# A change to a kernel

A Trainium2 kernel in raw Bass. Each change is traced through the code before it is run; then its result is given, and at the end why.

## The inputs

From the reference program:

~~~python
kernel_name = 'mk_flamingo_gated_d1_seqx_r4_9c292c'
~~~

The reference program's inputs, by name, type and shape:

~~~text
x: float32 [16, 128, 256]
ctx_1024: float32 [16, 128, 256]
mask_BxS2_bk0: bool [16, 128]
g_xattn: float32 [1]
g_ffn: float32 [1]
L0_xattn_Wq: float32 [256, 256]
L0_xattn_bq: float32 [256]
L0_xattn_Wk: float32 [256, 256]
L0_xattn_bk: float32 [256]
L0_xattn_Wo: float32 [256, 256]
L0_xattn_bo: float32 [256]
L0_ffn_weights: float32 [256, 256]
L0_ffn_scale: float32 [256]
L0_ffn_bias: float32 [256]
~~~

## The kernel

This version passes the check below. Parts that the changes do not touch are left out, as marked.

~~~python
from contextlib import ExitStack
import concourse.bass as bass
from concourse import mybir
ALU = mybir.AluOpType
ACT = mybir.ActivationFunctionType
AX = mybir.AxisListType
F32 = mybir.dt.float32
F32R = mybir.dt.float32r
U8 = mybir.dt.uint8
P = 128
EPS = 1e-5
CLIP = 100.0
MASKED = 3.0e38
CEILING = 1.5e38
def gated_xattn_ffn(nc, x, ctx, mask, g_xattn, g_ffn, wq, bq, wk, bk, wo, bo, w_ffn, scale_ffn, bias_ffn, out):
    B, S, D = x.shape
    assert S == P and ctx.shape[1] == P
    DC = D // P
    GB = 2
    G = B // GB
    T = GB * P
    L = G - 1
    x_rows = x.rearrange("b s d -> s b d")
    ctx_rows = ctx.rearrange("b s d -> s b d")
    out_rows = out.rearrange("b s d -> s b d")
    with ExitStack() as stack:
        def sb(name, shape, dt=F32):
            return stack.enter_context(nc.sbuf_tensor(name, shape, dt))
        def sem(name):
            return stack.enter_context(nc.semaphore(name))
        def bank(name):
            return stack.enter_context(nc.psum_tensor(name, [P, 512], F32))
# ... lines 33 to 38 left out
        ps_wT = by_chunk(f_bank)
        ps_wqk = [s[:, 0:D] for s in s_banks]
        ps_K0 = [ps_K[:, 0], f_bank[:, 0:T]]
# ... lines 42 to 44 left out
        ps_S = [s[:, 0:P] for s in s_banks]
        ps_PT = [s[:, P:2 * P] for s in s_banks]
        x_sb, ctx_sb = sb("x_sb", [P, B, D]), sb("ctx_sb", [P, B, D])
        xb_sb, x1_sb, out_sb = sb("xb_sb", [P, B, D]), sb("x1_sb", [P, B, D]), sb("out_sb", [P, B, D])
        xn = sb("xn", [P, B, D])
        mask_u8, mask_add = sb("mask_u8", [P, B, P], U8), sb("mask_add", [P, B, P])
        bn_x, bn_1 = sb("bn_x", [P, B, 6]), sb("bn_1", [P, B, 6])
        mv_x, mv_1 = sb("mv_x", [P, B, 2]), sb("mv_1", [P, B, 2])
        ve_x, ve_1 = sb("ve_x", [P, B]), sb("ve_1", [P, B])
        mr_x, nmr_x = sb("mr_x", [P, B]), sb("nmr_x", [P, B])
        rstd_x, rstd_1 = sb("rstd_x", [P, B]), sb("rstd_1", [P, B])
        smin, psum_p, recip_p = sb("smin", [P, B]), sb("psum_p", [P, B]), sb("recip_p", [P, B])
        xT = sb("xT", [P, 2, DC, T])
        cT_hi, cT_lo = sb("cT_hi", [P, 2, DC, T], F32R), sb("cT_lo", [P, 2, DC, T], F32R)
        K_sb = sb("K_sb", [P, 2, DC, T])
# ... lines 60 to 62 left out
        y_scaled, y_biased, y_clip = (sb(n, [P, 2, GB, D]) for n in ("y_scaled", "y_biased", "y_clip"))
        wq_sb, wk_sb, wo_sb = sb("wq_sb", [P, DC, D]), sb("wk_sb", [P, DC, D]), sb("wo_sb", [P, DC, D])
        wq_neg = sb("wq_neg", [P, DC, D])
        w_sb, w_sign2, w_mid = sb("w_sb", [P, DC, D]), sb("w_sign2", [P, DC, D]), sb("w_mid", [P, DC, D])
        wqk_hi, wqk_lo = sb("wqk_hi", [P, DC, D], F32R), sb("wqk_lo", [P, DC, D], F32R)
        woT_hi, woT_lo = sb("woT_hi", [P, DC, D], F32R), sb("woT_lo", [P, DC, D], F32R)
        wT, wT_scaled = sb("wT", [P, DC, D], F32R), sb("wT_scaled", [P, DC, D])
        wq_sum, wq_off, w_sum, w_mean = (sb(n, [P, DC]) for n in ("wq_sum", "wq_off", "w_sum", "w_mean"))
# ... lines 71 to 76 left out
        lim_pos, lim = sb("lim_pos", [P, 1]), sb("lim", [P, 2])
# ... lines 78 to 83 left out
        gates_loaded, bo_loaded, scale_loaded, bias_loaded, mask_loaded, stored = (
            sem(n) for n in ("gates_loaded", "bo_loaded", "scale_loaded", "bias_loaded", "mask_loaded", "stored"))
# ... lines 86 to 91 left out
        ps_wqk_ready, wqk_hi_ready, wqk_lo_ready, ps_u_ready, u_ready = (
            sem(n) for n in ("ps_wqk_ready", "wqk_hi_ready", "wqk_lo_ready", "ps_u_ready", "u_ready"))
        wT_scaled_ready = sem("wT_scaled_ready")
        ve_first_done, rstd_first_done, xn_first_done, ve_last_done = (
            sem(n) for n in ("ve_first_done", "rstd_first_done", "xn_first_done", "ve_last_done"))
        ps_K0_ready, zeros_ready, ones_ready, ps_gates_ready = (
            sem(n) for n in ("ps_K0_ready", "zeros_ready", "ones_ready", "ps_gates_ready"))
        ps_woT_ready, woT_hi_ready, woT_lo_ready = (sem(n) for n in ("ps_woT_ready", "woT_hi_ready", "woT_lo_ready"))
        sign2_ready, w_sum_ready, w_mean_ready, w_mid_ready, ps_wT_ready, wT_ready = (
            sem(n) for n in ("sign2_ready", "w_sum_ready", "w_mean_ready", "w_mid_ready", "ps_wT_ready", "wT_ready"))
        xT_prod, cT_prod, K_prod, Z_prod, S_prod, PT_prod, O_prod, x1T_prod, F_prod = (
            sem(n) for n in ("xT_prod", "cT_prod", "K_prod", "Z_prod", "S_prod", "PT_prod", "O_prod", "x1T_prod", "F_prod"))
        bn_x_done, mv_x_done, ve_x_done, rstd_x_done, mr_x_done, nmr_x_done, xn_done, xb_done = (
            sem(n) for n in ("bn_x_done", "mv_x_done", "ve_x_done", "rstd_x_done", "mr_x_done", "nmr_x_done", "xn_done",
                             "xb_done"))
        bn_1_done, mv_1_done, ve_1_done, rstd_1_done = (
            sem(n) for n in ("bn_1_done", "mv_1_done", "ve_1_done", "rstd_1_done"))
        xT_done, cT_hi_done, cT_lo_done, K_done, Z_done = (
            sem(n) for n in ("xT_done", "cT_hi_done", "cT_lo_done", "K_done", "Z_done"))
        t_done, p_done, PT_done, recip_done, x1_done = (
            sem(n) for n in ("t_done", "p_done", "PT_done", "recip_done", "x1_done"))
        x1T_hi_done, x1T_lo_done, scaled_done, biased_done, clip_done, out_done, pool_clip_done, pool_out_done = (
            sem(n) for n in ("x1T_hi_done", "x1T_lo_done", "scaled_done", "biased_done", "clip_done", "out_done",
                             "pool_clip_done", "pool_out_done"))
        last_biased_done = sem("last_biased_done")
        rows = lambda g: slice(g * GB, (g + 1) * GB)
        block = stack.enter_context(nc.Block())
        @block.sync
        def _(sp):
            def load_x(g):
                sp.dma_start(x_sb[:, rows(g), :], x_rows[:, rows(g), :]).then_inc(x_loaded[g], 16)
            def load_ctx(g):
                sp.dma_start(ctx_sb[:, rows(g), :], ctx_rows[:, rows(g), :]).then_inc(ctx_loaded[g], 16)
            sp.dma_start(wq_sb[:], wq.rearrange("(c p) d -> p c d", p=P)).then_inc(wq_loaded, 16)
            sp.dma_start(wk_sb[:], wk.rearrange("(c p) d -> p c d", p=P)).then_inc(wk_loaded, 16)
            load_x(0)
            load_ctx(0)
            sp.dma_start(wo_sb[:], wo.rearrange("(c p) d -> p c d", p=P)).then_inc(wo_loaded, 16)
            sp.dma_start(mask_u8[:], mask.rearrange("(o b) k -> o b k", o=1).to_broadcast([P, B, P])
                         ).then_inc(mask_loaded, 16)
            for k, v in enumerate((g_xattn, g_ffn)):
                sp.dma_start(gate_row[:, k:k + 1], v.rearrange("(o d) -> o d", o=1)).then_inc(gates_loaded, 16)
            load_x(1)
            load_ctx(1)
            load_x(2)
            sp.dma_start(bo_sb[:], bo.rearrange("(o d) -> o d", o=1).to_broadcast([P, D])).then_inc(bo_loaded, 16)
            sp.dma_start(w_sb[:], w_ffn.rearrange("(c p) d -> p c d", p=P)).then_inc(w_loaded, 16)
            load_ctx(2)
            sp.dma_start(scale_sb[:], scale_ffn.rearrange("(o d) -> o d", o=1).to_broadcast([P, D])
                         ).then_inc(scale_loaded, 16)
            sp.dma_start(bias_sb[:, 0, :], bias_ffn.rearrange("(o d) -> o d", o=1).to_broadcast([P, D])
                         ).then_inc(bias_loaded, 16)
            for g in range(3, G):
                load_x(g)
                load_ctx(g)
            for g in range(L):
                if g == L - 2:
                    sp.wait_ge(pool_out_done, GB)
                else:
                    sp.wait_ge(out_done, g + 1 if g < L - 2 else g)
                sp.dma_start(out_rows[:, rows(g), :], out_sb[:, rows(g), :]).then_inc(stored, 16)
            for b in range(GB):
                sp.wait_ge(out_done, L - 1 + b + 1)
                sp.dma_start(out_rows[:, L * GB + b, :], out_sb[:, L * GB + b, :]).then_inc(stored, 16)
            sp.wait_ge(stored, 16 * (G + 1))
        @block.scalar
        def _(act):
            for k, v in enumerate((bq, bk)):
                act.dma_start(vec_rows[k * DC:(k + 1) * DC, :], v.rearrange("(c p) -> c p", p=P)).then_inc(vecs_loaded, 16)
            def evict_cT_hi(g):
                act.wait_ge(cT_prod, g + 1)
                nc.scalar.copy(cT_hi[:, g % 2], ps_cT).then_inc(cT_hi_done, 1)
            def normalise_x(g):
                act.wait_ge(nmr_x_done, g)
                for b in range(GB):
                    r = g * GB + b
                    nc.scalar.activation(xn[:, r], x_sb[:, r], ACT.Identity, scale=rstd_x[:, r:r + 1],
                                         bias=nmr_x[:, r:r + 1]).then_inc(xn_done, 1)
            def evict_xT(g):
                act.wait_ge(xT_prod, g + 1)
                nc.scalar.copy(xT[:, g % 2], ps_xT).then_inc(xT_done, 1)
            def evict_K(g):
                act.wait_ge(K_prod, g)
                for m in range(DC):
                    nc.scalar.activation(K_sb[:, g % 2, m], ps_K[:, m], ACT.Identity, bias=u_col[:, m:m + 1]
                                         ).then_inc(K_done, 1)
            def evict_Z(g):
                act.wait_ge(Z_prod, g + 1)
                nc.scalar.copy(Z_sb[:, g % 2], ps_Z).then_inc(Z_done, 1)
            def exp(g, b):
                r = g * GB + b
                act.wait_ge(t_done, r + 1)
                nc.scalar.activation(p_sb[:, g % 2, b], t_sb[:, g % 2, b], ACT.Exp, scale=-1.0,
                                     bias=smin[:, r:r + 1], accum_out=psum_p[:, r:r + 1]).then_inc(p_done, 1)
            def evict_PT(g):
                for b in range(GB):
                    act.wait_ge(PT_prod, GB * g + b + 1)
                    nc.scalar.copy(PT_sb[:, g % 2, b], ps_PT[b]).then_inc(PT_done, 1)
            def evict_x1T_hi(g):
                act.wait_ge(x1T_prod, g + 1)
                nc.scalar.copy(x1T_hi[:, g % 2], ps_xT).then_inc(x1T_hi_done, 1)
            act.wait_ge(ps_wqk_ready, 1)
            nc.scalar.copy(wqk_hi[:, 0], ps_wqk[0]).then_inc(wqk_hi_ready, 1)
            act.wait_ge(ps_wqk_ready, DC)
            nc.scalar.copy(wqk_hi[:, 1], ps_wqk[1]).then_inc(wqk_hi_ready, 1)
            evict_cT_hi(0)
            act.wait_ge(u_ready, 1)
            act.wait_ge(ps_K0_ready, 1)
            nc.scalar.activation(K_sb[:, 0, 0], ps_K0[0], ACT.Identity, bias=u_col[:, 0:1]).then_inc(K_done, 1)
            act.wait_ge(ps_gates_ready, 1)
            nc.scalar.activation(tanh_g[:], ps_gates, ACT.Tanh).then_inc(tanh_ready, 1)
            act.wait_ge(ps_woT_ready, 1)
            act.wait_ge(tanh_ready, 1)
            nc.scalar.activation(woT_hi[:], by_chunk(z_bank), ACT.Identity, scale=tanh_g[:, 0:1]).then_inc(woT_hi_ready, 1)
            act.wait_ge(ps_K0_ready, DC)
            nc.scalar.activation(K_sb[:, 0, 1], ps_K0[1], ACT.Identity, bias=u_col[:, 1:2]).then_inc(K_done, 1)
            evict_cT_hi(1)
            exp(0, 0)
            exp(0, 1)
            evict_Z(0)
            evict_PT(0)
            evict_xT(1)
            normalise_x(2)
            for i in range(1, L):
                evict_K(i)
                if i == 1:
                    act.wait_ge(w_mean_ready, 1)
                    for c in range(DC):
                        nc.scalar.activation(w_mid[:, c], w_sign2[:, c], ACT.Identity, bias=w_mean[:, c:c + 1]
                                             ).then_inc(w_mid_ready, 1)
                evict_xT(i + 1)
                exp(i, 0)
                evict_x1T_hi(i - 1)
                exp(i, 1)
                if i == 1:
                    act.wait_ge(ps_wT_ready, 1)
                    nc.scalar.copy(wT[:], ps_wT).then_inc(wT_ready, 1)
                evict_cT_hi(i + 1)
                if i + 2 < G:
                    normalise_x(i + 2)
                evict_Z(i)
# ... lines 233 to 239 left out
            for b in range(GB):
                act.wait_ge(x1T_prod, L + b + 1)
                nc.scalar.copy(xT[:, 0, :, b * P:(b + 1) * P], last_x1T[b]).then_inc(x1T_hi_done, 1)
        @block.gpsimd
        def _(pool):
            nc.gpsimd.memset(ident[:], 0.0).then_inc(zeroed, 1)
            nc.gpsimd.memset(minus_half[:], -0.5).then_inc(half_ready, 1)
            nc.gpsimd.memset(ones_row[:], 1.0).then_inc(ones_ready, 1)
            pool.wait_ge(zeroed, 1)
            nc.gpsimd.affine_select(out=ident[:], in_=ident[:], compare_op=ALU.not_equal, fill=1.0, base=0,
                                    pattern=[[-1, P]], channel_multiplier=1).then_inc(ident_ready, 1)
            def norm_of_x(g):
                pool.wait_ge(mv_x_done, GB * (g + 1))
                nc.gpsimd.tensor_scalar(ve_x[:, rows(g)], mv_x[:, rows(g), 1], EPS, None, ALU.add).then_inc(ve_x_done, 1)
                pool.wait_ge(ve_x_done, g)
                nc.gpsimd.tensor_tensor(rstd_x[:, rows(g)], ve_x[:, rows(g)], minus_half[:], ALU.pow).then_inc(rstd_x_done, 1)
                pool.wait_ge(rstd_x_done, g)
                nc.gpsimd.tensor_tensor(mr_x[:, rows(g)], mv_x[:, rows(g), 0], rstd_x[:, rows(g)], ALU.mult).then_inc(mr_x_done, 1)
                pool.wait_ge(mr_x_done, g)
                nc.gpsimd.tensor_scalar(nmr_x[:, rows(g)], mr_x[:, rows(g)], -1.0, 1.0, ALU.mult, ALU.add
                                        ).then_inc(nmr_x_done, 1)
            def normalise_x(g):
                pool.wait_ge(nmr_x_done, g)
                for b in range(GB):
                    r = g * GB + b
                    nc.gpsimd.tensor_scalar(xn[:, r], x_sb[:, r], rstd_x[:, r:r + 1], nmr_x[:, r:r + 1],
                                            ALU.mult, ALU.add).then_inc(xn_done, 1)
            def rstd_of_x1(g):
                pool.wait_ge(mv_1_done, GB * (g + 1))
                nc.gpsimd.tensor_scalar(ve_1[:, rows(g)], mv_1[:, rows(g), 1], EPS, None, ALU.add).then_inc(ve_1_done, 1)
                pool.wait_ge(ve_1_done, g + 1)
                nc.gpsimd.tensor_tensor(rstd_1[:, rows(g)], ve_1[:, rows(g)], minus_half[:], ALU.pow).then_inc(rstd_1_done, 1)
            def rstd_of_last_x1(b):
                r = L * GB + b
                pool.wait_ge(ve_last_done, 1)
                nc.gpsimd.tensor_tensor(rstd_1[:, r:r + 1], ve_1[:, r:r + 1], minus_half[:, 0:1], ALU.pow
                                        ).then_inc(rstd_1_done, 1)
            def fold_affine():
                pool.wait_ge(scale_loaded, 16)
                nc.gpsimd.tensor_scalar(scale_g[:], scale_sb[:], tanh_g[:, 1:2], 1.0, ALU.mult, ALU.mult
                                        ).then_inc(affine_ready, 1)
                pool.wait_ge(bias_loaded, 16)
                nc.gpsimd.tensor_scalar(bias_g[:, 0], bias_sb[:, 0], tanh_g[:, 1:2], 1.0, ALU.mult, ALU.mult
                                        ).then_inc(affine_ready, 1)
                nc.gpsimd.tensor_scalar(lim_pos[:], tanh_g[:, 1:2], CLIP, 1.0, ALU.mult, ALU.mult).then_inc(lim_pos_ready, 1)
                pool.wait_ge(lim_pos_ready, 1)
                nc.gpsimd.tensor_scalar(lim[:, 0:1], tanh_g[:, 1:2], -CLIP, lim_pos[:], ALU.mult, ALU.max).then_inc(lim_ready, 1)
                nc.gpsimd.tensor_scalar(lim[:, 1:2], tanh_g[:, 1:2], -CLIP, lim_pos[:], ALU.mult, ALU.min).then_inc(lim_ready, 1)
                pool.wait_ge(affine_ready, 2)
            def clip(g):
                for b in range(GB):
                    pool.wait_ge(biased_done, GB * g + b + 1)
                    nc.gpsimd.tensor_scalar(y_clip[:, g % 2, b], y_biased[:, g % 2, b], lim[:, 0:1], lim[:, 1:2],
                                            ALU.min, ALU.max).then_inc(pool_clip_done, 1)
            def add_x1(g):
                for b in range(GB):
                    pool.wait_ge(pool_clip_done, b + 1)
                    nc.gpsimd.tensor_tensor(out_sb[:, GB * g + b], y_clip[:, g % 2, b], x1_sb[:, GB * g + b], ALU.add
                                            ).then_inc(pool_out_done, 1)
            def scale_weights(c):
                if c == 0:
                    pool.wait_ge(wT_ready, 1)
                nc.gpsimd.tensor_tensor(wT_scaled[:, c], wT[:, c].bitcast(F32), scale_g[:], ALU.mult
                                        ).then_inc(wT_scaled_ready, 1)
            def mask_terms(g):
                nc.gpsimd.tensor_scalar(mask_add[:, rows(g)], mask_u8[:, rows(g)], MASKED, 1.0, ALU.mult, ALU.mult
                                        ).then_inc(mask_ready, 1)
            def add_bo(g):
                for b in range(GB):
                    r = g * GB + b
                    nc.gpsimd.tensor_tensor(xb_sb[:, r], x_sb[:, r], bo_g[:], ALU.add).then_inc(xb_done, 1)
            def add_bias_of(g, b):
                pool.wait_ge(scaled_done, GB * g + b + 1)
                nc.gpsimd.tensor_tensor(y_biased[:, g % 2, b], y_scaled[:, g % 2, b], bias_g[:, 0], ALU.add
                                        ).then_inc(biased_done, 1)
            def add_bias(g):
                for b in range(GB):
                    add_bias_of(g, b)
            pool.wait_ge(half_ready, 1)
            pool.wait_ge(ve_first_done, 1)
            nc.gpsimd.tensor_tensor(rstd_x[:, rows(0)], ve_x[:, rows(0)], minus_half[:], ALU.pow).then_inc(rstd_first_done, 1)
            pool.wait_ge(mask_loaded, 16)
            mask_terms(0)
            norm_of_x(1)
            normalise_x(1)
            pool.wait_ge(tanh_ready, 1)
            pool.wait_ge(bo_loaded, 16)
            nc.gpsimd.tensor_scalar(bo_g[:], bo_sb[:], tanh_g[:, 0:1], 1.0, ALU.mult, ALU.mult).then_inc(bo_g_ready, 1)
            norm_of_x(2)
            pool.wait_ge(bo_g_ready, 1)
            add_bo(0)
            mask_terms(1)
            norm_of_x(3)
            fold_affine()
            for i in range(1, L):
                if i >= 2:
                    add_bias(i - 2)
                    if i + 2 < G:
                        norm_of_x(i + 2)
                if i == 1:
                    rstd_of_x1(0)
                    add_bo(1)
                else:
                    add_bo(i)
                    if i == L - 1:
                        add_bo(L)
                    rstd_of_x1(i - 1)
                mask_terms(i + 1)
                if i in (3, 4):
                    scale_weights(i - 3)
            add_bias(L - 2)
            pool.wait_ge(lim_ready, 2)
            clip(L - 2)
            rstd_of_x1(L - 1)
            add_x1(L - 2)
            add_bias(L - 1)
            clip(L - 1)
            for b in range(GB):
                rstd_of_last_x1(b)
        @block.vector
        def _(dve):
            def stats_x(g):
                dve.wait_ge(x_loaded[g], 16)
                for b in range(GB):
                    nc.vector.bn_stats(bn_x[:, g * GB + b], x_sb[:, g * GB + b]).then_inc(bn_x_done, 1)
                for b in range(GB):
                    dve.wait_ge(bn_x_done, GB * g + b + 1)
                    nc.vector.bn_aggr(mv_x[:, g * GB + b], bn_x[:, g * GB + b]).then_inc(mv_x_done, 1)
            def stats_x1(g):
                for b in range(GB):
                    dve.wait_ge(x1_done, GB * g + b + 1)
                    nc.vector.bn_stats(bn_1[:, g * GB + b], x1_sb[:, g * GB + b]).then_inc(bn_1_done, 1)
                for b in range(GB):
                    dve.wait_ge(bn_1_done, GB * g + b + 1)
                    nc.vector.bn_aggr(mv_1[:, g * GB + b], bn_1[:, g * GB + b]).then_inc(mv_1_done, 1)
            def split_cT(g):
                dve.wait_ge(cT_hi_done, g + 1)
                nc.vector.tensor_tensor(cT_lo[:, g % 2], ps_cT, cT_hi[:, g % 2].bitcast(F32), ALU.subtract
                                        ).then_inc(cT_lo_done, 1)
            def split_x1T(g):
                dve.wait_ge(x1T_hi_done, g + 1)
                nc.vector.tensor_tensor(x1T_lo[:, g % 2], ps_xT, x1T_hi[:, g % 2].bitcast(F32), ALU.subtract
                                        ).then_inc(x1T_lo_done, 1)
            def mask_and_min(g):
                dve.wait_ge(mask_ready, g + 1)
                for b in range(GB):
                    r = g * GB + b
                    dve.wait_ge(S_prod, r + 1)
                    nc.vector.tensor_tensor_reduce(t_sb[:, g % 2, b], ps_S[b], mask_add[:, r], 1.0, CEILING,
                                                   ALU.add, ALU.min, smin[:, r:r + 1]).then_inc(t_done, 1)
            def residual(g):
                dve.wait_ge(p_done, GB * (g + 1))
                nc.vector.reciprocal(recip_p[:, rows(g)], psum_p[:, rows(g)]).then_inc(recip_done, 1)
                dve.wait_ge(recip_done, g + 1)
                dve.wait_ge(xb_done, GB * (g + 1))
                dve.wait_ge(O_prod, g + 1)
                for b in range(GB):
                    r = g * GB + b
                    nc.vector.scalar_tensor_tensor(out=x1_sb[:, r], in0=ps_O[:, b], scalar=recip_p[:, r:r + 1],
                                                   in1=xb_sb[:, r], op0=ALU.mult, op1=ALU.add).then_inc(x1_done, 1)
            def last_x1(b):
                r = L * GB + b
                dve.wait_ge(recip_done, L + b + 1)
                dve.wait_ge(xb_done, r + 1)
                dve.wait_ge(O_prod, L + b + 1)
                nc.vector.scalar_tensor_tensor(out=x1_sb[:, r], in0=last_O[b], scalar=recip_p[:, r:r + 1],
                                               in1=xb_sb[:, r], op0=ALU.mult, op1=ALU.add).then_inc(x1_done, 1)
            def stats_last_x1(b):
                r = L * GB + b
                dve.wait_ge(x1_done, r + 1)
                nc.vector.bn_stats(bn_1[:, r], x1_sb[:, r]).then_inc(bn_1_done, 1)
            def aggregate_last_x1(b):
                r = L * GB + b
                dve.wait_ge(bn_1_done, r + 1)
                nc.vector.bn_aggr(mv_1[:, r], bn_1[:, r]).then_inc(mv_1_done, 1)
            def last_y(b):
                r = L * GB + b
                dve.wait_ge(rstd_1_done, L + b + 1)
                dve.wait_ge(F_prod, G + b + 1)
                nc.vector.scalar_tensor_tensor(out=y_biased[:, L % 2, b], in0=last_F[b], scalar=rstd_1[:, r:r + 1],
                                               in1=bias_g[:, 0], op0=ALU.mult, op1=ALU.add).then_inc(last_biased_done, 1)
            def clip_last(b):
                dve.wait_ge(last_biased_done, b + 1)
                nc.vector.tensor_scalar(y_clip[:, L % 2, b], y_biased[:, L % 2, b], lim[:, 0:1], lim[:, 1:2],
                                        ALU.min, ALU.max).then_inc(clip_done, 1)
            def add_last_x1(b):
                r = L * GB + b
                dve.wait_ge(clip_done, L - 2 + b + 1)
                nc.vector.tensor_tensor(out_sb[:, r], y_clip[:, L % 2, b], x1_sb[:, r], ALU.add).then_inc(out_done, 1)
            def scale_y(g):
                if g == 0:
                    dve.wait_ge(affine_ready, 1)
                dve.wait_ge(rstd_1_done, g + 1)
                dve.wait_ge(F_prod, g + 1)
                for b in range(GB):
                    r = g * GB + b
                    nc.vector.scalar_tensor_tensor(out=y_scaled[:, g % 2, b], in0=ps_F[:, b], scalar=rstd_1[:, r:r + 1],
                                                   in1=scale_g[:], op0=ALU.mult, op1=ALU.mult).then_inc(scaled_done, 1)
            def clip_y(g):
                if g == 0:
                    dve.wait_ge(lim_ready, 2)
                dve.wait_ge(biased_done, GB * (g + 1))
                nc.vector.tensor_scalar(y_clip[:, g % 2], y_biased[:, g % 2], lim[:, 0:1], lim[:, 1:2], ALU.min, ALU.max
                                        ).then_inc(clip_done, 1)
            def add_x1(g):
                dve.wait_ge(clip_done, g + 1)
                nc.vector.tensor_tensor(out_sb[:, rows(g)], y_clip[:, g % 2], x1_sb[:, rows(g)], ALU.add
                                        ).then_inc(out_done, 1)
            nc.vector.memset(zeros[:], 0.0).then_inc(zeros_ready, 1)
            dve.wait_ge(wq_loaded, 16)
            nc.vector.tensor_reduce(wq_sum[:], wq_sb[:], AX.X, ALU.add).then_inc(wq_sum_ready, 1)
            dve.wait_ge(ps_vec_ready, 1)
            nc.vector.tensor_scalar(bq_mean[:], ps_vec[:, 0:DC], 1.0 / D, None, ALU.mult).then_inc(bq_ready, 1)
            nc.vector.tensor_copy(bk_col[:], ps_vec[:, DC:2 * DC]).then_inc(bk_ready, 1)
            dve.wait_ge(bq_ready, 1)
            dve.wait_ge(wq_sum_ready, 1)
            nc.vector.scalar_tensor_tensor(out=wq_off[:], in0=wq_sum[:], scalar=1.0 / D, in1=bq_mean[:],
                                           op0=ALU.mult, op1=ALU.subtract).then_inc(wq_off_ready, 1)
            dve.wait_ge(wq_off_ready, 1)
            for c in range(DC):
                nc.vector.tensor_scalar(wq_neg[:, c], wq_sb[:, c], -1.0, wq_off[:, c:c + 1], ALU.mult, ALU.add
                                        ).then_inc(wq_neg_ready, 1)
            dve.wait_ge(wqk_hi_ready, 1)
            nc.vector.tensor_tensor(wqk_lo[:, 0], ps_wqk[0], wqk_hi[:, 0].bitcast(F32), ALU.subtract
                                    ).then_inc(wqk_lo_ready, 1)
            stats_x(0)
            dve.wait_ge(mv_x_done, GB)
            nc.vector.tensor_scalar(ve_x[:, rows(0)], mv_x[:, rows(0), 1], EPS, None, ALU.add).then_inc(ve_first_done, 1)
            dve.wait_ge(wqk_hi_ready, DC)
            nc.vector.tensor_tensor(wqk_lo[:, 1], ps_wqk[1], wqk_hi[:, 1].bitcast(F32), ALU.subtract
                                    ).then_inc(wqk_lo_ready, 1)
            split_cT(0)
            dve.wait_ge(ps_u_ready, 1)
            nc.vector.tensor_copy(u_col[:], ps_u).then_inc(u_ready, 1)
            dve.wait_ge(rstd_first_done, 1)
            for b in range(GB):
                nc.vector.tensor_scalar(xn[:, b], x_sb[:, b], mv_x[:, b, 0:1], rstd_x[:, b:b + 1], ALU.subtract, ALU.mult
                                        ).then_inc(xn_first_done, 1)
            stats_x(1)
            dve.wait_ge(xT_prod, 1)
            nc.vector.tensor_scalar(xT[:, 0], ps_xT, 1.0, None, ALU.add).then_inc(xT_done, 1)
            dve.wait_ge(woT_hi_ready, 1)
            nc.vector.scalar_tensor_tensor(out=woT_lo[:], in0=by_chunk(z_bank), scalar=tanh_g[:, 0:1],
                                           in1=woT_hi[:].bitcast(F32), op0=ALU.mult, op1=ALU.subtract
                                           ).then_inc(woT_lo_ready, 1)
            stats_x(2)
            mask_and_min(0)
            split_cT(1)
            dve.wait_ge(w_loaded, 16)
            nc.vector.tensor_scalar(w_sign2[:], w_sb[:], 0.0, 2.0, ALU.is_ge, ALU.mult).then_inc(sign2_ready, 1)
            dve.wait_ge(sign2_ready, 1)
            nc.vector.tensor_reduce(w_sum[:], w_sign2[:], AX.X, ALU.add).then_inc(w_sum_ready, 1)
            dve.wait_ge(w_sum_ready, 1)
            nc.vector.tensor_scalar(w_mean[:], w_sum[:], -1.0 / D, None, ALU.mult).then_inc(w_mean_ready, 1)
            stats_x(3)
            for i in range(1, L):
                residual(i - 1)
                mask_and_min(i)
                stats_x1(i - 1)
                split_x1T(i - 1)
                split_cT(i + 1)
                if i >= 2:
                    clip_y(i - 2)
                scale_y(i - 1)
                if 2 <= i < L - 1:
                    add_x1(i - 2)
                if i + 3 < G:
                    stats_x(i + 3)
            residual(L - 1)
            stats_x1(L - 1)
            split_x1T(L - 1)
            add_x1(L - 3)
            mask_and_min(L)
            dve.wait_ge(rstd_1_done, L)
            for b in range(GB):
                r = (L - 1) * GB + b
                dve.wait_ge(F_prod, L + b)
                nc.vector.scalar_tensor_tensor(out=y_scaled[:, (L - 1) % 2, b], in0=F_before_last[b],
                                               scalar=rstd_1[:, r:r + 1], in1=scale_g[:], op0=ALU.mult, op1=ALU.mult
                                               ).then_inc(scaled_done, 1)
            for b in range(GB):
                r = L * GB + b
                dve.wait_ge(p_done, r + 1)
                nc.vector.reciprocal(recip_p[:, r:r + 1], psum_p[:, r:r + 1]).then_inc(recip_done, 1)
            for b in range(GB):
                last_x1(b)
            for b in range(GB):
                stats_last_x1(b)
            for b in range(GB):
                aggregate_last_x1(b)
            dve.wait_ge(mv_1_done, GB * G)
            nc.vector.tensor_scalar(ve_1[:, rows(L)], mv_1[:, rows(L), 1], EPS, None, ALU.add).then_inc(ve_last_done, 1)
            dve.wait_ge(pool_clip_done, 2 * GB)
            nc.vector.tensor_tensor(out_sb[:, rows(L - 1)], y_clip[:, (L - 1) % 2], x1_sb[:, rows(L - 1)], ALU.add
                                    ).then_inc(out_done, 1)
            last_y(0)
            clip_last(0)
            last_y(1)
            add_last_x1(0)
            clip_last(1)
            add_last_x1(1)
        @block.tensor
        def _(pe):
            def transposes(dst, src):
                for b in range(GB):
                    for c in range(DC):
                        last = nc.tensor.transpose(dst[:, c, b * P:(b + 1) * P], src[:, b, c * P:(c + 1) * P], ident[:])
                return last
            def accumulate(dst, pairs):
                for n, (lhsT, rhs) in enumerate(pairs):
                    last = nc.tensor.matmul(dst, lhsT, rhs, start=(n == 0), stop=(n == len(pairs) - 1))
                return last
            def transpose_x(g):
                if g == 0:
                    pe.wait_ge(xn_first_done, GB)
                else:
                    pe.wait_ge(xn_done, GB * g)
                if g >= 3:
                    pe.wait_ge(x1T_lo_done, g - 2)
                elif g >= 1:
                    pe.wait_ge(xT_done, g)
                transposes(ps_xT, xn[:, rows(g)]).then_inc(xT_prod, 1)
            def transpose_ctx(g):
                pe.wait_ge(ctx_loaded[g], 16)
                if g >= 1:
                    pe.wait_ge(cT_lo_done, g)
                transposes(ps_cT, ctx_sb[:, rows(g)]).then_inc(cT_prod, 1)
            def transpose_x1(g):
                pe.wait_ge(x1_done, GB * (g + 1))
                pe.wait_ge(xT_done, min(g + 3, G))
                transposes(ps_xT, x1_sb[:, rows(g)]).then_inc(x1T_prod, 1)
            def K_pairs(g, m):
                pairs = []
                for c in range(DC):
                    w_hi, w_lo = (w[:, c, m * P:(m + 1) * P] for w in (wqk_hi, wqk_lo))
                    pairs += [(w_hi, cT_hi[:, g % 2, c]), (w_hi, cT_lo[:, g % 2, c]), (w_lo, cT_hi[:, g % 2, c])]
                return pairs
            def project_first_K(m):
                pe.wait_ge(cT_lo_done, 1)
                pe.wait_ge(wqk_lo_ready, DC)
                accumulate(ps_K0[m], K_pairs(0, m)).then_inc(ps_K0_ready, 1)
            def project_K(g):
                pe.wait_ge(cT_lo_done, g + 1)
                pe.wait_ge(K_done, DC * g)
                for m in range(DC):
                    last = accumulate(ps_K[:, m], K_pairs(g, m))
                last.then_inc(K_prod, 1)
            def project_Z(g):
                pe.wait_ge(cT_lo_done, g + 1)
                if g >= 1:
                    pe.wait_ge(Z_done, g)
                else:
                    pe.wait_ge(woT_lo_ready, 1)
                for b in range(GB):
                    pairs = []
                    for c in range(DC):
                        c_hi, c_lo = (t[:, g % 2, c, b * P:(b + 1) * P] for t in (cT_hi, cT_lo))
                        pairs += [(c_hi, woT_hi[:, c]), (c_hi, woT_lo[:, c]), (c_lo, woT_hi[:, c])]
                    last = accumulate(ps_Z[:, b], pairs)
                last.then_inc(Z_prod, 1)
            def scores(g):
                pe.wait_ge(xT_done, g + 1)
                pe.wait_ge(K_done, DC * (g + 1))
                for b in range(GB):
                    if g >= 1:
                        pe.wait_ge(PT_done, GB * (g - 1) + b + 1)
                    accumulate(ps_S[b], [(xT[:, g % 2, c, b * P:(b + 1) * P], K_sb[:, g % 2, c, b * P:(b + 1) * P])
                                         for c in range(DC)]).then_inc(S_prod, 1)
            def transpose_p(g):
                for b in range(GB):
                    pe.wait_ge(p_done, GB * g + b + 1)
                    nc.tensor.transpose(ps_PT[b], p_sb[:, g % 2, b], ident[:]).then_inc(PT_prod, 1)
            def attend(g):
                pe.wait_ge(Z_done, g + 1)
                if g >= 1:
                    pe.wait_ge(x1_done, GB * g)
                for b in range(GB):
                    pe.wait_ge(PT_done, GB * g + b + 1)
                    last = nc.tensor.matmul(ps_O[:, b], PT_sb[:, g % 2, b], Z_sb[:, g % 2, b], start=True, stop=True)
                last.then_inc(O_prod, 1)
            def ffn(g):
                pe.wait_ge(x1T_lo_done, g + 1)
                if g >= 1:
                    pe.wait_ge(scaled_done, GB * g)
                else:
                    pe.wait_ge(wT_ready, 1)
                for b in range(GB):
                    pairs = []
                    for c in range(DC):
                        pairs += [(t[:, g % 2, c, b * P:(b + 1) * P], wT[:, c]) for t in (x1T_hi, x1T_lo)]
                    last = accumulate(ps_F[:, b], pairs)
                last.then_inc(F_prod, 1)
            def ffn_before_last(b):
                pe.wait_ge(x1T_lo_done, L)
                if b == 0:
                    pe.wait_ge(scaled_done, GB * (L - 1))
                else:
                    pe.wait_ge(Z_done, G)
                pairs = []
                for c in range(DC):
                    pairs += [(t[:, (L - 1) % 2, c, b * P:(b + 1) * P], wT[:, c]) for t in (x1T_hi, x1T_lo)]
                accumulate(F_before_last[b], pairs).then_inc(F_prod, 1)
            def attend_last(b):
                pe.wait_ge(Z_done, G)
                pe.wait_ge(PT_done, GB * L + b + 1)
                if b == 0:
                    pe.wait_ge(x1_done, GB * L)
                nc.tensor.matmul(last_O[b], PT_sb[:, L % 2, b], Z_sb[:, L % 2, b], start=True, stop=True
                                 ).then_inc(O_prod, 1)
            def transpose_last_x1(b):
                pe.wait_ge(x1_done, GB * L + b + 1)
                for c in range(DC):
                    last = nc.tensor.transpose(last_x1T[b][:, c], x1_sb[:, GB * L + b, c * P:(c + 1) * P], ident[:])
                last.then_inc(x1T_prod, 1)
            def last_ffn(b):
                pe.wait_ge(x1T_hi_done, L + b + 1)
                pe.wait_ge(wT_scaled_ready, DC)
                accumulate(last_F[b], [(xT[:, 0, c, b * P:(b + 1) * P], wT_scaled[:, c]) for c in range(DC)]
                           ).then_inc(F_prod, 1)
            def warm_up(n):
                for _ in range(n):
                    nc.tensor.matmul(f_bank[:, 0:P], zeros[:], zeros[:], start=True, stop=True)
            def multiply_weights(m):
                accumulate(ps_wqk[m], [(wk_sb[:, e, m * P:(m + 1) * P], wq_neg[:, e]) for e in range(DC)]
                           ).then_inc(ps_wqk_ready, 1)
# ... lines 665 to 667 left out
            pe.wait_ge(vecs_loaded, 32)
            nc.tensor.transpose(ps_vec, vec_rows[:], ident[0:2 * DC, 0:2 * DC]).then_inc(ps_vec_ready, 1)
            warm_up(3)
            pe.wait_ge(wk_loaded, 16)
            pe.wait_ge(wq_neg_ready, DC)
            multiply_weights(0)
            multiply_weights(1)
            transpose_ctx(0)
            pe.wait_ge(bk_ready, 1)
            for m in range(DC):
                last = accumulate(ps_u[:, m:m + 1], [(wq_neg[:, e, m * P:(m + 1) * P], bk_col[:, e:e + 1])
                                                     for e in range(DC)])
            last.then_inc(ps_u_ready, 1)
            pe.wait_ge(wo_loaded, 16)
            transposes(by_chunk(z_bank), wo_sb).then_inc(ps_woT_ready, 1)
            project_first_K(0)
            transpose_x(0)
            pe.wait_ge(gates_loaded, 32)
            pe.wait_ge(ones_ready, 1)
            pe.wait_ge(u_ready, 1)
            nc.tensor.matmul(ps_gates, ones_row[:], gate_row[:], start=True, stop=True).then_inc(ps_gates_ready, 1)
            project_first_K(1)
            transpose_ctx(1)
            scores(0)
            project_Z(0)
            transpose_p(0)
            transpose_x(1)
            for i in range(1, L):
                project_K(i)
                if i == 1:
                    attend(0)
                    transpose_x(2)
                else:
                    transpose_x(i + 1)
                    attend(i - 1)
                scores(i)
                transpose_ctx(i + 1)
                transpose_x1(i - 1)
                if i == 1:
                    pe.wait_ge(w_mid_ready, DC)
                    transposes(ps_wT, w_mid).then_inc(ps_wT_ready, 1)
                project_Z(i)
                transpose_p(i)
                ffn(i - 1)
            attend(L - 1)
            project_K(L)
            transpose_x1(L - 1)
            project_Z(L)
            scores(L)
            ffn_before_last(0)
# ... lines 718 to 725 left out
_INS = ['x', 'ctx_1024', 'mask_BxS2_bk0', 'g_xattn', 'g_ffn', 'L0_xattn_Wq', 'L0_xattn_bq', 'L0_xattn_Wk', 'L0_xattn_bk',
        'L0_xattn_Wo', 'L0_xattn_bo', 'L0_ffn_weights', 'L0_ffn_scale', 'L0_ffn_bias']
_OUTS = [((16, 128, 256), 'float32')]
def kernel(**inputs):
# ... lines 730 to 735 left out
    for name in _INS:
        a = _np.ascontiguousarray(inputs[name])
        arrays[f"in_{name}_dram"] = a
        args.append(nc.dram_tensor(f"in_{name}_dram", a.shape, _mybir.dt.from_np(a.dtype), kind="ExternalInput").ap())
    for i, (shape, dtype) in enumerate(_OUTS):
        dt = _mybir.dt.from_np(_np.dtype(dtype))
        args.append(nc.dram_tensor(f"out_{i}_dram", shape, dt, kind="ExternalOutput").ap())
# ... lines 743 to 747 left out
~~~

## The check

Each version is built for the chip and then run in the instruction-level simulator with its race detector on. The run must end, and the outputs must be finite and agree with the reference within bounds. A version can fail by a data race, a semaphore race, a deadlock, NaN or inf, wrong values, a read of memory that it has not written, or a refusal by the build. The simulator fills memory that was never written with NaN and refuses most reads of bytes that still belong to an earlier tile.

## Change 1, to the kernel above

~~~diff
--- before.py
+++ after.py
@@ -145,14 +145,17 @@
                 load_x(g)
                 load_ctx(g)
             for g in range(L):
-                if g == L - 2:
-                    sp.wait_ge(pool_out_done, GB)
+                if g < L - 2:
+                    sp.wait_ge(out_done, g + 1)
                 else:
-                    sp.wait_ge(out_done, g + 1 if g < L - 2 else g)
+                    sp.wait_ge(pool_out_done, GB + g - L + 2)
+                    if g == L - 1:
+                        sp.wait_ge(out_done, L - 1)
                 sp.dma_start(out_rows[:, rows(g), :], out_sb[:, rows(g), :]).then_inc(stored, 16)
-            for b in range(GB):
-                sp.wait_ge(out_done, L - 1 + b + 1)
-                sp.dma_start(out_rows[:, L * GB + b, :], out_sb[:, L * GB + b, :]).then_inc(stored, 16)
+            sp.wait_ge(pool_out_done, GB + 2)
+            sp.dma_start(out_rows[:, L * GB, :], out_sb[:, L * GB, :]).then_inc(stored, 16)
+            sp.wait_ge(out_done, L)
+            sp.dma_start(out_rows[:, L * GB + 1, :], out_sb[:, L * GB + 1, :]).then_inc(stored, 16)
             sp.wait_ge(stored, 16 * (G + 1))
         @block.scalar
         def _(act):
@@ -211,16 +214,15 @@
             evict_Z(0)
             evict_PT(0)
             evict_xT(1)
-            normalise_x(2)
             for i in range(1, L):
                 evict_K(i)
                 if i == 1:
-                    act.wait_ge(w_mean_ready, 1)
-                    for c in range(DC):
-                        nc.scalar.activation(w_mid[:, c], w_sign2[:, c], ACT.Identity, bias=w_mean[:, c:c + 1]
-                                             ).then_inc(w_mid_ready, 1)
-                evict_xT(i + 1)
-                exp(i, 0)
+                    normalise_x(2)
+                    exp(1, 0)
+                    evict_xT(2)
+                else:
+                    evict_xT(i + 1)
+                    exp(i, 0)
                 evict_x1T_hi(i - 1)
                 exp(i, 1)
                 if i == 1:
@@ -291,11 +293,13 @@
                     pool.wait_ge(biased_done, GB * g + b + 1)
                     nc.gpsimd.tensor_scalar(y_clip[:, g % 2, b], y_biased[:, g % 2, b], lim[:, 0:1], lim[:, 1:2],
                                             ALU.min, ALU.max).then_inc(pool_clip_done, 1)
+            def add_x1_of(g, b):
+                pool.wait_ge(pool_clip_done, GB * (g - L + 2) + b + 1)
+                nc.gpsimd.tensor_tensor(out_sb[:, GB * g + b], y_clip[:, g % 2, b], x1_sb[:, GB * g + b], ALU.add
+                                        ).then_inc(pool_out_done, 1)
             def add_x1(g):
                 for b in range(GB):
-                    pool.wait_ge(pool_clip_done, b + 1)
-                    nc.gpsimd.tensor_tensor(out_sb[:, GB * g + b], y_clip[:, g % 2, b], x1_sb[:, GB * g + b], ALU.add
-                                            ).then_inc(pool_out_done, 1)
+                    add_x1_of(g, b)
             def scale_weights(c):
                 if c == 0:
                     pool.wait_ge(wT_ready, 1)
@@ -329,7 +333,6 @@
             pool.wait_ge(bo_g_ready, 1)
             add_bo(0)
             mask_terms(1)
-            norm_of_x(3)
             fold_affine()
             for i in range(1, L):
                 if i >= 2:
@@ -338,6 +341,7 @@
                         norm_of_x(i + 2)
                 if i == 1:
                     rstd_of_x1(0)
+                    norm_of_x(3)
                     add_bo(1)
                 else:
                     add_bo(i)
@@ -353,9 +357,15 @@
             rstd_of_x1(L - 1)
             add_x1(L - 2)
             add_bias(L - 1)
+            pool.wait_ge(out_done, L - 2)
             clip(L - 1)
+            add_x1_of(L - 1, 0)
             for b in range(GB):
                 rstd_of_last_x1(b)
+            pool.wait_ge(last_biased_done, 1)
+            nc.gpsimd.tensor_scalar(y_clip[:, L % 2, 0], y_biased[:, L % 2, 0], lim[:, 0:1], lim[:, 1:2],
+                                    ALU.min, ALU.max).then_inc(pool_clip_done, 1)
+            add_x1_of(L, 0)
         @block.vector
         def _(dve):
             def stats_x(g):
@@ -418,14 +428,13 @@
                 dve.wait_ge(F_prod, G + b + 1)
                 nc.vector.scalar_tensor_tensor(out=y_biased[:, L % 2, b], in0=last_F[b], scalar=rstd_1[:, r:r + 1],
                                                in1=bias_g[:, 0], op0=ALU.mult, op1=ALU.add).then_inc(last_biased_done, 1)
-            def clip_last(b):
-                dve.wait_ge(last_biased_done, b + 1)
-                nc.vector.tensor_scalar(y_clip[:, L % 2, b], y_biased[:, L % 2, b], lim[:, 0:1], lim[:, 1:2],
+            def clip_last_y():
+                r = B - 1
+                dve.wait_ge(last_biased_done, GB)
+                nc.vector.tensor_scalar(y_clip[:, L % 2, 1], y_biased[:, L % 2, 1], lim[:, 0:1], lim[:, 1:2],
                                         ALU.min, ALU.max).then_inc(clip_done, 1)
-            def add_last_x1(b):
-                r = L * GB + b
-                dve.wait_ge(clip_done, L - 2 + b + 1)
-                nc.vector.tensor_tensor(out_sb[:, r], y_clip[:, L % 2, b], x1_sb[:, r], ALU.add).then_inc(out_done, 1)
+                dve.wait_ge(clip_done, L - 1)
+                nc.vector.tensor_tensor(out_sb[:, r], y_clip[:, L % 2, 1], x1_sb[:, r], ALU.add).then_inc(out_done, 1)
             def scale_y(g):
                 if g == 0:
                     dve.wait_ge(affine_ready, 1)
@@ -459,39 +468,41 @@
             for c in range(DC):
                 nc.vector.tensor_scalar(wq_neg[:, c], wq_sb[:, c], -1.0, wq_off[:, c:c + 1], ALU.mult, ALU.add
                                         ).then_inc(wq_neg_ready, 1)
+            stats_x(0)
+            dve.wait_ge(mv_x_done, GB)
+            nc.vector.tensor_scalar(ve_x[:, rows(0)], mv_x[:, rows(0), 1], EPS, None, ALU.add).then_inc(ve_first_done, 1)
             dve.wait_ge(wqk_hi_ready, 1)
             nc.vector.tensor_tensor(wqk_lo[:, 0], ps_wqk[0], wqk_hi[:, 0].bitcast(F32), ALU.subtract
                                     ).then_inc(wqk_lo_ready, 1)
-            stats_x(0)
-            dve.wait_ge(mv_x_done, GB)
-            nc.vector.tensor_scalar(ve_x[:, rows(0)], mv_x[:, rows(0), 1], EPS, None, ALU.add).then_inc(ve_first_done, 1)
+            dve.wait_ge(rstd_first_done, 1)
+            for b in range(GB):
+                nc.vector.tensor_scalar(xn[:, b], x_sb[:, b], mv_x[:, b, 0:1], rstd_x[:, b:b + 1], ALU.subtract, ALU.mult
+                                        ).then_inc(xn_first_done, 1)
             dve.wait_ge(wqk_hi_ready, DC)
             nc.vector.tensor_tensor(wqk_lo[:, 1], ps_wqk[1], wqk_hi[:, 1].bitcast(F32), ALU.subtract
                                     ).then_inc(wqk_lo_ready, 1)
             split_cT(0)
             dve.wait_ge(ps_u_ready, 1)
             nc.vector.tensor_copy(u_col[:], ps_u).then_inc(u_ready, 1)
-            dve.wait_ge(rstd_first_done, 1)
-            for b in range(GB):
-                nc.vector.tensor_scalar(xn[:, b], x_sb[:, b], mv_x[:, b, 0:1], rstd_x[:, b:b + 1], ALU.subtract, ALU.mult
-                                        ).then_inc(xn_first_done, 1)
-            stats_x(1)
             dve.wait_ge(xT_prod, 1)
             nc.vector.tensor_scalar(xT[:, 0], ps_xT, 1.0, None, ALU.add).then_inc(xT_done, 1)
+            stats_x(1)
             dve.wait_ge(woT_hi_ready, 1)
             nc.vector.scalar_tensor_tensor(out=woT_lo[:], in0=by_chunk(z_bank), scalar=tanh_g[:, 0:1],
                                            in1=woT_hi[:].bitcast(F32), op0=ALU.mult, op1=ALU.subtract
                                            ).then_inc(woT_lo_ready, 1)
-            stats_x(2)
             mask_and_min(0)
             split_cT(1)
+            stats_x(2)
             dve.wait_ge(w_loaded, 16)
             nc.vector.tensor_scalar(w_sign2[:], w_sb[:], 0.0, 2.0, ALU.is_ge, ALU.mult).then_inc(sign2_ready, 1)
             dve.wait_ge(sign2_ready, 1)
             nc.vector.tensor_reduce(w_sum[:], w_sign2[:], AX.X, ALU.add).then_inc(w_sum_ready, 1)
             dve.wait_ge(w_sum_ready, 1)
             nc.vector.tensor_scalar(w_mean[:], w_sum[:], -1.0 / D, None, ALU.mult).then_inc(w_mean_ready, 1)
-            stats_x(3)
+            dve.wait_ge(w_mean_ready, 1)
+            for c in range(DC):
+                nc.vector.tensor_scalar(w_mid[:, c], w_sign2[:, c], w_mean[:, c:c + 1], None, ALU.add).then_inc(w_mid_ready, 1)
             for i in range(1, L):
                 residual(i - 1)
                 mask_and_min(i)
@@ -503,12 +514,13 @@
                 scale_y(i - 1)
                 if 2 <= i < L - 1:
                     add_x1(i - 2)
+                if i == 1:
+                    stats_x(3)
                 if i + 3 < G:
                     stats_x(i + 3)
             residual(L - 1)
             stats_x1(L - 1)
             split_x1T(L - 1)
-            add_x1(L - 3)
             mask_and_min(L)
             dve.wait_ge(rstd_1_done, L)
             for b in range(GB):
@@ -521,6 +533,7 @@
                 r = L * GB + b
                 dve.wait_ge(p_done, r + 1)
                 nc.vector.reciprocal(recip_p[:, r:r + 1], psum_p[:, r:r + 1]).then_inc(recip_done, 1)
+            add_x1(L - 3)
             for b in range(GB):
                 last_x1(b)
             for b in range(GB):
@@ -529,15 +542,12 @@
                 aggregate_last_x1(b)
             dve.wait_ge(mv_1_done, GB * G)
             nc.vector.tensor_scalar(ve_1[:, rows(L)], mv_1[:, rows(L), 1], EPS, None, ALU.add).then_inc(ve_last_done, 1)
+            last_y(0)
             dve.wait_ge(pool_clip_done, 2 * GB)
-            nc.vector.tensor_tensor(out_sb[:, rows(L - 1)], y_clip[:, (L - 1) % 2], x1_sb[:, rows(L - 1)], ALU.add
+            nc.vector.tensor_tensor(out_sb[:, L * GB - 1], y_clip[:, (L - 1) % 2, 1], x1_sb[:, L * GB - 1], ALU.add
                                     ).then_inc(out_done, 1)
-            last_y(0)
-            clip_last(0)
             last_y(1)
-            add_last_x1(0)
-            clip_last(1)
-            add_last_x1(1)
+            clip_last_y()
         @block.tensor
         def _(pe):
             def transposes(dst, src):
@@ -575,9 +585,19 @@
                     pairs += [(w_hi, cT_hi[:, g % 2, c]), (w_hi, cT_lo[:, g % 2, c]), (w_lo, cT_hi[:, g % 2, c])]
                 return pairs
             def project_first_K(m):
-                pe.wait_ge(cT_lo_done, 1)
-                pe.wait_ge(wqk_lo_ready, DC)
-                accumulate(ps_K0[m], K_pairs(0, m)).then_inc(ps_K0_ready, 1)
+                w = [[t[:, c, m * P:(m + 1) * P] for c in range(DC)] for t in (wqk_hi, wqk_lo)]
+                pairs = ([(w[0][c], cT_hi[:, 0, c]) for c in range(DC)] + [(w[1][c], cT_hi[:, 0, c]) for c in range(DC)]
+                         + [(w[0][c], cT_lo[:, 0, c]) for c in range(DC)])
+                for n, (lhsT, rhs) in enumerate(pairs):
+                    if n == 0:
+                        pe.wait_ge(wqk_hi_ready, DC)
+                        pe.wait_ge(cT_hi_done, 1)
+                    elif n == DC:
+                        pe.wait_ge(wqk_lo_ready, DC)
+                    elif n == 2 * DC:
+                        pe.wait_ge(cT_lo_done, 1)
+                    last = nc.tensor.matmul(ps_K0[m], lhsT, rhs, start=(n == 0), stop=(n == len(pairs) - 1))
+                last.then_inc(ps_K0_ready, 1)
             def project_K(g):
                 pe.wait_ge(cT_lo_done, g + 1)
                 pe.wait_ge(K_done, DC * g)
@@ -605,6 +625,15 @@
                         pe.wait_ge(PT_done, GB * (g - 1) + b + 1)
                     accumulate(ps_S[b], [(xT[:, g % 2, c, b * P:(b + 1) * P], K_sb[:, g % 2, c, b * P:(b + 1) * P])
                                          for c in range(DC)]).then_inc(S_prod, 1)
+            def first_scores():
+                pe.wait_ge(xT_done, 1)
+                for c in range(DC):
+                    pe.wait_ge(K_done, c + 1)
+                    for b in range(GB):
+                        last = nc.tensor.matmul(ps_S[b], xT[:, 0, c, b * P:(b + 1) * P], K_sb[:, 0, c, b * P:(b + 1) * P],
+                                                start=(c == 0), stop=(c == DC - 1))
+                        if c == DC - 1:
+                            last.then_inc(S_prod, 1)
             def transpose_p(g):
                 for b in range(GB):
                     pe.wait_ge(p_done, GB * g + b + 1)
@@ -680,15 +709,15 @@
             last.then_inc(ps_u_ready, 1)
             pe.wait_ge(wo_loaded, 16)
             transposes(by_chunk(z_bank), wo_sb).then_inc(ps_woT_ready, 1)
+            transpose_x(0)
             project_first_K(0)
-            transpose_x(0)
             pe.wait_ge(gates_loaded, 32)
             pe.wait_ge(ones_ready, 1)
             pe.wait_ge(u_ready, 1)
             nc.tensor.matmul(ps_gates, ones_row[:], gate_row[:], start=True, stop=True).then_inc(ps_gates_ready, 1)
             project_first_K(1)
             transpose_ctx(1)
-            scores(0)
+            first_scores()
             project_Z(0)
             transpose_p(0)
             transpose_x(1)
@@ -696,16 +725,18 @@
                 project_K(i)
                 if i == 1:
                     attend(0)
+                    scores(1)
                     transpose_x(2)
+                    transpose_ctx(2)
+                    transpose_x1(0)
+                    pe.wait_ge(w_mid_ready, DC)
+                    transposes(ps_wT, w_mid).then_inc(ps_wT_ready, 1)
                 else:
                     transpose_x(i + 1)
                     attend(i - 1)
-                scores(i)
-                transpose_ctx(i + 1)
-                transpose_x1(i - 1)
-                if i == 1:
-                    pe.wait_ge(w_mid_ready, DC)
-                    transposes(ps_wT, w_mid).then_inc(ps_wT_ready, 1)
+                    scores(i)
+                    transpose_ctx(i + 1)
+                    transpose_x1(i - 1)
                 project_Z(i)
                 transpose_p(i)
                 ffn(i - 1)
~~~

### Trace

1. Hunks in order (B=16, GB=2, G=8, L=7, D=256, DC=2).
 - SP stores: new waits on `pool_out_done` and `out_done`; the last two rows are stored singly.
 - ACT: `normalise_x(2)` moves into trip 1, `w_mid` leaves ACT, and `exp(1, 0)` precedes `evict_xT(2)`.
 - Pool: `add_x1_of` is new; `norm_of_x(3)` moves after `rstd_of_x1(0)`; the tail gains `out_done` and `last_biased_done` waits, a clip and two adds.
 - DVE: `clip_last_y`; head reordered (`stats_x`, `xn`, `xT`); `w_mid` computed here; `stats_x(3)` at the end of trip 1; `add_x1(L - 3)` later; `last_y(0)` before the `pool_clip_done` wait.
 - PE: `project_first_K` in three phases, `first_scores`, `transpose_x(0)` earlier, trip 1 reordered.

2. SP counts. DVE `add_x1(0..3)` gives `out_done` 1..4 and `add_x1(4)` gives 5, so stores g=0..4 wait for 1..5. For g=5, `GB + g - L + 2` = 2, the two Pool adds of group 5. For g=6 it is 3 (row 12), plus `out_done` 6 (row 13, DVE). Then `pool_out_done` 4 covers row 14 and `out_done` 7 covers row 15. Stores number 7 + 2 = 9, and `16 * (G + 1)` = 144 agrees.

3. Pool clip counts. `clip(5)` gives 1, 2; `clip(6)` gives 3, 4; the last clip gives 5. `add_x1_of` waits: g=5 for 1, 2; (6,0) for 3; (7,0) for 5. DVE's `2 * GB` = 4 covers `y_clip[:, 0, 1]`, which it reads for row 13. `clip_done` reaches 5 through `clip_y(0..4)`, then 6 in `clip_last_y`, whose wait is L-1 = 6. All match.

4. Does `clip(6)` overwrite slot 0 of `y_clip` while the delayed `add_x1(4)` reads it? `pool.wait_ge(out_done, L - 2)` needs 5, which is exactly that add. Can that wait lock? Before `add_x1(4)`, DVE needs `p_done` 16, so `mask_and_min(7)`, so `mask_terms(7)`, which Pool issued in trip 6. Nothing there needs `clip(6)`. Closed.

5. `last_y(0)` now writes `y_biased[:, 1, 0]` before the wait for `pool_clip_done` 4. Is the read by Pool's `clip(5)` finished? `last_y(0)` waits for `rstd_1_done` 8. Groups 0..6 give 7, and the eighth comes from `rstd_of_last_x1(0)`. Pool passed `pool_clip_done` 1 and 2 in `add_x1(5)` before that instruction, so the read is ordered by semaphores.

6. `clip_last_y` writes `y_clip[:, 1, 1]`, last read by Pool's `add_x1_of(5, 1)`. `rstd_1_done` 9 comes from a later Pool instruction. Each Q7 core takes its share in order and completion needs all eight cores (the Trainium skill, GPSIMD Engine Reference), so that read is over. Pool's own rewrite of `y_clip[:, 1, 0]` comes after its earlier read and after its wait for `pool_clip_done` 3, a count raised by a Pool instruction later than that read.

7. Pool's reads of DVE data in the tail: `y_biased[:, 1, 0]` is covered by `last_biased_done` 1, `x1_sb` row 12 by `mv_1_done` 14, and row 14 by `ve_last_done`, which DVE raises after waiting on `x1_done` and the statistics. All operands of the new Pool instructions are in SBUF, and Pool already had the same ops before the change, so they are legal there.

8. DVE head. `stats_x(0)` then `ve_first_done`; Pool answers with `rstd_first_done` after only memsets and `half_ready`. `xn[:, b]` follows without any PE dependency. Then `wqk_hi_ready` 2, `split_cT(0)`, `ps_u_ready`, and `xT_prod` 1. PE reaches `transpose_x(0)` after `ps_u` and `wo_loaded`, needing only `xn_first_done` 2. `project_first_K(0)` then needs `wqk_lo_ready` 2 and `cT_lo_done` 1, both already produced by DVE. `woT_hi_ready` needs `ps_K0_ready` 1 and the gates. No cycle.

9. `xn_first_done` formerly followed the `u_col` copy; now it precedes it. Could `transpose_x(0)` write the bank DVE reads as `ps_u`? The placement of `ps_u` is in left-out lines. The explicit `pe.wait_ge(u_ready, 1)` ahead of `ps_gates` suggests those two share a bank. `ps_gates` in the `ps_xT` bank would overwrite or collide with the eviction of `xT`, since no wait stood between `transpose_x(0)` and it in the earlier code. The sharing is thus unlikely, though not printed. `ps_K0[0]` starting earlier than `cT_lo_done` bypasses no printed reader of its bank: the `u_col` copy was already later than `cT_lo_done`.

10. `project_first_K` arithmetic: hi·hi, lo·hi, hi·lo, six matmuls, start on the first and stop on the last. Each operand has its wait before first use. `first_scores` opens two groups at once, but `ps_S[0]` and `ps_S[1]` are in different banks, so neither start clears the other's bits (PSUM page of the Trainium skill). `K_done` 1 and 2 match chunks 0 and 1. `S_prod` rises to 1 and 2 at c=1 in order b=0, b=1.

11. `stats_x(2)` now follows `mask_and_min(0)` and `split_cT(1)`. Pool's `norm_of_x(2)` waits for it; does either DVE step need something after it in Pool? `mask_terms(0)` is issued before `norm_of_x(1)`, and `split_cT(1)` needs ACT and PE only. `add_bo(0)` then feeds `residual(0)`, later on DVE. Closed.

12. Trip 1. ACT: `evict_K(1)`, `normalise_x(2)` (`nmr_x_done` 2), `exp(1, 0)`, `evict_xT(2)`. PE: `project_K(1)`, `attend(0)`, `scores(1)` with `xT_done` 2, `K_done` 4, `PT_done` 1 and 2, all earlier on ACT. `transpose_x(2)` needs `xn_done` 4, made up of Pool's 2 and ACT's 2. ACT's increments cannot satisfy `transpose_x(1)`'s wait for 2, since ACT passed `xT_prod` 2 first. `transpose_x1(0)` needs `xT_done` 3 from `evict_xT(2)`. DVE's `mask_and_min(1)` gives `t_done` 3, 4 after `residual(0)`. No cycle.

13. `stats_x(3)` after `scale_y(0)` is the riskiest placement: ACT's `normalise_x(3)` now hangs on F_prod 1. `ffn(0)` needs `wT_ready`, `x1T_lo_done` 1, and before it `p_done` 4 and `Z_done` 1. ACT issues all its part (`evict_x1T_hi(0)`, `exp(1,1)`, `wT` and `evict_cT_hi(2)` included) before `normalise_x(3)`. `scale_y(0)` also needs `rstd_1_done` 1, which Pool issues before `norm_of_x(3)`. `norm_of_x(3)` waits for `mv_x_done` 8, which `stats_x(3)` provides. `add_bo(1)` behind it is needed only in trip 2.

14. `w_mid` on DVE: `w_sign2` plus `w_mean` (already negative), after `w_mean_ready`; two increments match `w_mid_ready` DC. Same values as the ACT form. A later trip (i=3) keeps its old order.

15. Forecast: the counts close and no wait cycle appears. The riskiest new access is `last_y(0)` into `y_biased[:, 1, 0]`, closed by `dve.wait_ge(rstd_1_done, L + b + 1)`. The residual doubt is the unprinted bank of `ps_u`. A pass is expected.

Verdict before the run: it passes the check (chance of passing: 86 in 100).

### Result

The version passed the check. It also gave the right result on a Trainium2 chip.

## Why change 1 passed

A near version failed with a data race:

~~~text
RaceCondition: Single-core race (core 0)
WRITE(y_clip) without proper synchronization with prior op READ(y_clip) which is DVE instruction #174, but this WRITE is only synchronized with DVE instructions through #171.
Prior Instruction I-799 : DVE TensorTensor wait:S[clip_done]>=5 out=[dt.float32@out_sb_set+2048:[[4096, 128], [1, 512]]] in=[dt.float32@y_clip_set:[[1024, 128], [1, 512]], dt.float32@x1_sb_set+2048:[[4096, 128], [1, 512]]] op=AluOpType.add  update:S[out_done]++1
[cut]
~~~

From that version to this one:

~~~diff
--- before.py
+++ after.py
@@ -358,4 +358,5 @@
             add_x1(L - 2)
             add_bias(L - 1)
+            pool.wait_ge(out_done, L - 2)
             clip(L - 1)
             add_x1_of(L - 1, 0)
~~~

The easiest place to break was slot 0 of `y_clip`. The change moves DVE's `add_x1(L - 3)`, group 4, behind the group-6 `scaled_done` increments and the two reciprocals. Pool's `clip(L - 1)`, group 6, writes the same slot, since 4 % 2 = 6 % 2 = 0. Its chain `scaled_done` 14, `add_bias(6)`, `biased_done` 14 then proves nothing about that read.

The line that orders them is `pool.wait_ge(out_done, L - 2)`. `add_x1(0..3)` raises `out_done` to 4 and `add_x1(4)` to 5, the awaited value. No cycle follows: the add needs `p_done` 15 and 16, and `mask_terms(7)` was issued earlier on Pool.

The near version lacks only that line. Its message names the read: `clip_done>=5`, `y_clip_set` at offset 0, and `out_sb_set+2048`, which is row 8 (8 × 256). DVE was covered only through #171. By the printed DVE order that is the second group-6 `y_scaled` write; two reciprocals follow, then #174. The writer is not named; in the printed code only Pool's `clip(6)` writes slot 0 after `clip_y(4)`.

In the kernel before the change, `add_x1(L - 3)` stood ahead of those increments, so the `scaled_done` chain covered it.

The deciding rule, from the message and code: where only semaphore counts order two engines, as here, a write on one must follow, directly or through a chain of waits, a count raised by the last reader or by a later compute instruction of its engine. The near version on a chip: not run.

The trace in hindsight. The forecast was right. Step 4 decided it: it found the delayed read of slot 0 and closed it with the wait for 5, the pair that the near version's message confirms.

Step 8 is false in "without any PE dependency": the `xn` writes follow `dve.wait_ge(wqk_hi_ready, 1)`, which ACT raises after PE's `ps_wqk_ready` 1. It is also false in "after only memsets and `half_ready`": a `zeroed` wait and an `affine_select` come first.

Step 9 is false in "no wait stood between": waits on `gates_loaded`, `ones_ready` and `u_ready` stood there, though none on `xT_done`. That step guessed at left-out bank assignments; the pass leaves no failure there. Step 10's separate banks also rest on left-out definitions.

To carry over. When a buffer's last read is moved later on one engine, recheck each other engine's next write to that double-buffer slot: a wait that is to order it should need, directly or through other engines' waits, a count raised by the moved read or by a later compute or drain instruction of its engine, not one that used to follow it.
